# A change to a kernel

A Trainium2 kernel in Tile for eight cores. Each change is traced through the code before it is run; then its result is given, and at the end why.

## The inputs

From the reference program:

~~~python
kernel_name = 'mk_adj_preln_d1_adj_r2_febfc6'
_drawn_inputs = setup_float32
def setup_float32(seed: int=0):
    np.random.seed(seed)
    _w = jnp.asarray
    def _rec_inputs():
        import jax
        import jax.numpy as jnp
        _gk = jax.random.key(0)
        x = -0.0005207 + 1.001 * jax.random.normal(jax.random.fold_in(_gk, 1), (4096, 128), jnp.float32)
        _w = (1.0 + jnp.arange(4096, dtype=jnp.float32)) ** (-0.5)
        _w = _w / _w.mean()
        _pij = jnp.clip(0.000976562 * _w[:, None] * _w[None, :], 0.0, 1.0)
        _a = jax.random.uniform(jax.random.fold_in(_gk, 2), (4096, 4096)) < _pij
        _a = jnp.logical_or(_a, jnp.eye(4096, dtype=bool))
        _af = _a.astype(jnp.float32)
        adj = _af
        return (x, adj)
    x, adj = _rec_inputs()
    def _L0_gnn_setup():
        import jax, jax.numpy as jnp
        import numpy as np
        EPS = 1e-08
        NEG = -10000000000.0
        def _l2norm(v):
            n = jnp.sqrt(jnp.sum(v * v, axis=-1, keepdims=True))
            return v / jnp.maximum(n, EPS)
        key = jax.random.key(0)
        k1, k2, k3 = jax.random.split(key, 3)
        N, M, D = (4096, 4096, 128)
        x = jax.random.normal(k1, (N, D), dtype=jnp.float32)
        y = jax.random.normal(k2, (M, D), dtype=jnp.float32)
        adj = (jax.random.uniform(k3, (N, M)) < 0.02).astype(jnp.float32)
        adj = adj.at[jnp.arange(N), jnp.arange(N) % M].set(1.0)
        return {'x': x, 'y': y, 'adj': adj}
    _L0_gnn_all = _L0_gnn_setup()
    _L0_gnn_in = {k: v for k, v in _L0_gnn_all.items() if k in ('y',)}
    del _L0_gnn_all
    return {'x': x, 'adj': adj, 'L0_gnn_y': _L0_gnn_in['y']}
def setup_float32(seed=0):
    import zlib
    import numpy as np
    out = dict(_drawn_inputs(seed))
    spreads = {}
    factors = {}
    for name, (base, spread) in spreads.items():
        noise = np.random.default_rng([zlib.crc32(name.encode()), seed]).standard_normal(out[name].shape)
        drawn = base * np.exp(spread * noise) if base else spread * noise
        out[name] = jnp.asarray(drawn.astype(out[name].dtype))
    for name, factor in factors.items():
        out[name] = (out[name] * factor).astype(out[name].dtype)
    return out
def setup_inputs():
    return {k: jnp.asarray(v).astype(jnp.bfloat16) for k, v in setup_float32(0).items()}
~~~

## The kernel

This version passes the check below.

~~~python
import math
from concourse import mybir
from concourse.libnrt import PhysicalAddress, get_dma_mask_from_physical, logical_to_physical_core_id
from concourse.masks import make_identity
BF = mybir.dt.bfloat16
F32 = mybir.dt.float32
ALU = mybir.AluOpType
ACTF = mybir.ActivationFunctionType
N, D, R = 4096, 128, 8
Q = N // R
J = Q // 128
T = N // 128
NY = 4
TY = T // NY
NA = 8
TA = T // NA
GROUPS = (((0, 2), (2, 2), (4, 4)), ((0, 2), (2, 2), (4, 4)))
LAST = 3
TINY = 2.0 ** -60
def input_shard_spec():
    return {
        "x": (("core_a", "core_b", "hbm"), None),
        "adj": (("core_a", "core_b", "hbm"), None),
    }
def kernel(tc, ins, outs):
    nc = tc.nc
    with (
        tc.sbuf_pool(name="const", bufs=1) as cp,
        tc.sbuf_pool(name="work", bufs=10) as wp,
        tc.psum_pool(name="ps_acc", bufs=1) as pacc,
        tc.psum_pool(name="ps_s", bufs=3) as pss,
        tc.psum_pool(name="ps_m", bufs=2) as psm,
    ):
        with tc.manual_schedule():
            body(tc, nc, ins["x"], ins["adj"], ins["L0_gnn_y"], outs[0], cp, wp, pacc, pss, psm)
def body(tc, nc, x, adj, y, out, cp, wp, pacc, pss, psm):
    x_sb = cp.tile([128, J, D], BF, name="x_sb")
    kT = [cp.tile([128, 1, TY * 128], BF, name=f"kT{c}") for c in range(NY)]
    adjT = [cp.tile([128, TA, Q], BF, name=f"adjT{c}") for c in range(NA)]
    yb = [cp.tile([128, TY, D + 1], BF, name=f"yb{c}") for c in range(NY)]
    nc.sync.dma_start(out=x_sb[:].rearrange("p (h i) d -> p h i d", h=2),
                      in_=x[:, :].rearrange("(h p i) d -> p h i d", h=2, p=128))
    for c in range(NY):
        nc.sync.dma_start_transpose(out=kT[c][:], in_=y[c * TY * 128:(c + 1) * TY * 128, :])
    for a in range(NA):
        nc.sync.dma_start_transpose(out=adjT[a][:], in_=adj[:, a * TA * 128:(a + 1) * TA * 128])
    nc.scalar.preload_act_table_set("natural_log_exp_and_others")
    zeros = cp.tile([128, Q], BF, name="zeros")
    nc.vector.memset(zeros[:], 0.0)
    every = [[cp.tile([128, n, 2, D], BF, name=f"every{h}{k}") for k, (_, n) in enumerate(GROUPS[h])] for h in range(2)]
    mine = [e[0][:, 0] for e in every]
    for e in every[0]:
        nc.vector.memset(e[:], 0.0)
    ident = cp.tile([128, 128], BF, name="ident")
    make_identity(nc, ident[:])
    ones = cp.tile([128, 1], BF, name="ones")
    nc.gpsimd.memset(ones[:], 1.0)
    mean_w = cp.tile([128, 128], BF, name="mean_w")
    nc.gpsimd.memset(mean_w[:], TINY / N)
    fall = cp.tile([128, D + 1], BF, name="fall")
    nc.gpsimd.memset(fall[:, D:D + 1], 2.0 * TINY)
    ln_half = cp.tile([128, 1], F32, name="ln_half")
    nc.gpsimd.memset(ln_half[:], -math.log(2.0))
    half = cp.tile([128, TY], F32, name="half")
    nc.gpsimd.memset(half[:], -0.5)
    for c in range(NY):
        nc.gpsimd.memset(yb[c][:, :, D:D + 1], 2.0)
    for e in every[1]:
        nc.gpsimd.memset(e[:], 0.0)
    st = cp.tile([128, J, 6], F32, name="st")
    mv = cp.tile([128, J, 2], F32, name="mv")
    veps = cp.tile([128, J], F32, name="veps")
    vs = cp.tile([128, J], F32, name="vs")
    ss = cp.tile([128, J], F32, name="ss")
    lnq = cp.tile([128, J], F32, name="lnq")
    rq = cp.tile([128, J], F32, name="rq")
    rstd = cp.tile([128, J], F32, name="rstd")
    cc = cp.tile([128, J, D], BF, name="cc")
    cs = cp.tile([128, J, D], BF, name="cs")
    qn = cp.tile([128, J, D], BF, name="qn")
    qT = cp.tile([128, 2, 128, 2], BF, name="qT")
    sq = [cp.tile([128, TY * 128], BF, name=f"sq{c}") for c in range(NY)]
    misc = pacc.tile([128, 512], F32, name="misc")
    ssk, ymb = misc[:, 0:T], misc[:, 128:128 + D]
    ssm = cp.tile([128, T], F32, name="ssm")
    rk = cp.tile([128, T], F32, name="rk")
    banks = [pacc.tile([128, 512], F32, name=f"acc{h}") for h in range(2)]
    accA, accB = (b[:, 0:2 * (D + 1)].rearrange("p (i d) -> p i d", i=2) for b in banks)
    acc = [accA[:, 0], accA[:, 1], accB[:, 0], accB[:, 1]]
    base = cp.tile([128, J, D], F32, name="base")
    ysum = cp.tile([128, TA, D], F32, name="ysum")
    ysumb = cp.tile([128, TA, D], BF, name="ysumb")
    z = cp.tile([128, J], F32, name="z")
    zd = cp.tile([128, J, 128], BF, name="zd")
    r = cp.tile([128, J], F32, name="r")
    yps, ss_, es, ps_ = {}, {}, {}, {}
    def warm(n):
        w = pss.tile([128, Q], F32, name="s_ps", tag="s")
        for _ in range(n):
            nc.tensor.matmul(w[:], zeros[:, 0:128], zeros[:], start=True, stop=True)
    def square(c, eng, lo=0, hi=TY):
        s = slice(lo * 128, hi * 128)
        eng.tensor_mul(sq[c][:, s], kT[c][:, 0, s], kT[c][:, 0, s])
    def key_sums(c, lo=0, hi=TY):
        for u in range(lo, hi):
            t = c * TY + u
            nc.tensor.matmul(ssk[:, t:t + 1], sq[c][:, u * 128:(u + 1) * 128], ones[:], start=True, stop=True)
    def key_norms(c, lo=0, hi=TY):
        s = slice(c * TY + lo, c * TY + hi)
        nc.vector.tensor_scalar(ssm[:, s], ssk[:, s], 1e-16, 1.0 / 65536.0, ALU.max, ALU.mult)
        nc.gpsimd.tensor_tensor(rk[:, s], ssm[:, s], half[:, 0:hi - lo], ALU.pow)
    def y_transpose(c, lo=0, hi=TY):
        if lo == 0 and c < 2:
            yps[c] = psm.tile([128, TY, 128], BF, name="yps", tag="m")
        elif lo == 0:
            yps[c] = banks[c - 2][:].bitcast(BF).rearrange("p (u d) -> p u d", u=TY)
        for u in range(lo, hi):
            nc.tensor.transpose(yps[c][:, u, :], kT[c][:, 0, u * 128:(u + 1) * 128], ident[:])
    def y_evac(c):
        nc.vector.tensor_copy(yb[c][:, :, 0:D], yps[c][:, :, :])
    def sum_y(c, i):
        v = yb[c][:, i * TA:(i + 1) * TA, 0:D]
        if c == 0 and i == 0:
            nc.gpsimd.tensor_copy(ysum[:], v)
        else:
            nc.gpsimd.tensor_add(ysumb[:] if c == NY - 1 and i else ysum[:], ysum[:], v)
    warm(8)
    for h in range(2):
        for j in (2 * h, 2 * h + 1):
            nc.vector.bn_stats(st[:, j, :], x_sb[:, j, :])
        for j in (2 * h, 2 * h + 1):
            nc.vector.bn_aggr(mv[:, j, :], st[:, j, :])
        for j in (2 * h, 2 * h + 1):
            nc.vector.tensor_scalar(cc[:, j, :], x_sb[:, j, :], mv[:, j, 0:1], 0.0, ALU.subtract, ALU.max)
            if j < 3:
                nc.scalar.activation(cs[:, j, :], cc[:, j, :], ACTF.Square, accum_out=ss[:, j:j + 1])
    nc.vector.tensor_scalar(vs[:], mv[:, :, 1], 1e-5, 1e-16, ALU.add, ALU.mult)
    nc.vector.scalar_tensor_tensor(cs[:, 3, :], cc[:, 3, :], 1.0, cc[:, 3, :], ALU.mult, ALU.mult, accum_out=ss[:, 3:4])
    h0 = TY // 2
    square(0, nc.gpsimd, 0, h0)
    nc.vector.tensor_max(ss[:], ss[:], vs[:])
    nc.scalar.activation(lnq[:], ss[:], ACTF.Ln, scale=65536.0)
    nc.scalar.activation(rq[:], lnq[:], ACTF.Exp, scale=-0.5)
    nc.vector.tensor_scalar_add(veps[:], mv[:, :, 1], 1e-5)
    square(0, nc.vector, h0, TY)
    y_transpose(0)
    key_sums(0, 0, h0)
    key_norms(0, 0, h0)
    y_transpose(1)
    warm(2)
    qps = [pss.tile([128, 2 * J, 128], BF, name="qps", tag="s") for _ in range(2)]
    nc.scalar.activation(qn[:, 1, :], cc[:, 1, :], ACTF.Copy, scale=rq[:, 1:2])
    for j in (0, 2, 3):
        nc.vector.tensor_scalar(qn[:, j, :], cc[:, j, :], rq[:, j:j + 1], None, ALU.mult)
    square(1, nc.vector, 0, h0)
    for j in range(J):
        nc.tensor.transpose(qps[j // 2][:, j % 2, :], qn[:, j, :], ident[:])
    nc.scalar.activation(qT[:, 0].rearrange("d p i -> d i p"), qps[0][:, 0:2], ACTF.Copy)
    nc.vector.tensor_copy(qT[:, 1], qps[1][:, 0:2].rearrange("d i p -> d p i"))
    key_sums(0, h0, TY)
    key_norms(0, h0, TY)
    square(1, nc.vector, h0, TY)
    y_transpose(2, 0, h0)
    nc.scalar.activation(rstd[:], veps[:], ACTF.Ln)
    nc.scalar.activation(rstd[:], rstd[:], ACTF.Exp, scale=-0.5, bias=ln_half[:])
    qTf = qT[:].rearrange("d h p i -> d (h p i)")
    def scores(t):
        pool, tag = (psm, "m") if t >= 4 and (t - 4) % 5 in (0, 4) else (pss, "s")
        s_ps = pool.tile([128, Q], F32, name="s_ps", tag=tag)
        u = t % TY
        nc.tensor.matmul(s_ps[:], kT[t // TY][:, 0, u * 128:(u + 1) * 128], qTf, start=True, stop=True)
        ss_[t] = s_ps
        es[t] = wp.tile([128, Q], BF, name="e")
        ps_[t] = wp.tile([128, 2, 128, 2], BF, name="p")
    def exps(t, h=None):
        q = slice(0, Q) if h is None else slice(h * 256, h * 256 + 256)
        nc.scalar.activation(es[t][:, q], ss_[t][:, q], ACTF.Exp, scale=rk[:, t:t + 1])
    def mask(t, h=None):
        q = slice(0, Q) if h is None else slice(h * 256, h * 256 + 256)
        nc.vector.tensor_mul(ps_[t][:].rearrange("k h p i -> k (h p i)")[:, q], es[t][:, q], adjT[t // TA][:, t % TA, q])
    def pv(t, hs=(0, 1)):
        for h in hs:
            for i in range(2):
                nc.tensor.matmul(acc[2 * h + i], ps_[t][:, h, :, i], yb[t // TY][:, t % TY, :],
                                 start=(t == 0 and i == 0), stop=(t == T - 1), skip_group_check=True)
    def residual(j):
        nc.vector.scalar_tensor_tensor(base[:, j, :], cc[:, j, :], rstd[:, j:j + 1], x_sb[:, j, :], ALU.mult, ALU.add)
    def empty_rows():
        for h, a in enumerate((accA, accB)):
            nc.vector.tensor_scalar(z[:, 2 * h:2 * h + 2], a[:, :, D], 1e-6, None, ALU.is_lt)
    def finish(j):
        nc.vector.scalar_tensor_tensor(mine[j // 2][:, j % 2], acc[j][:, 0:D], r[:, j:j + 1], base[:, j, :], ALU.mult, ALU.add)
    def step(t):
        scores(t)
        if t < T - LAST:
            exps(t)
    es[0] = wp.tile([128, Q], BF, name="e")
    ps_[0] = wp.tile([128, 2, 128, 2], BF, name="p")
    s0 = [pss.tile([128, Q], F32, name="s_ps", tag="s") for _ in range(2)]
    for h in range(2):
        nc.tensor.matmul(s0[h][:, 0:256], kT[0][:, 0, 0:128], qTf[:, h * 256:h * 256 + 256], start=True, stop=True)
        nc.scalar.activation(es[0][:, h * 256:h * 256 + 256], s0[h][:, 0:256], ACTF.Exp, scale=rk[:, 0:1])
    step(1)
    y_transpose(2, h0, TY)
    key_sums(1)
    step(2)
    step(3)
    y_transpose(3)
    y_evac(0)
    key_norms(1)
    y_evac(2)
    y_evac(3)
    sum_y(0, 0)
    sum_y(0, 1)
    done = 0
    ahead = 3
    for t in range(T - LAST):
        while ahead < min(T - 1, t + (4 if t < 3 else 5)):
            ahead += 1
            step(ahead)
        mask(t)
        if t == 1:
            y_evac(1)
        if t == 4:
            square(2, nc.vector)
        if t == 7:
            key_sums(2)
            key_norms(2)
            sum_y(1, 0)
            sum_y(1, 1)
        if t == 8:
            square(3, nc.vector)
        if t == 11:
            key_sums(3)
            key_norms(3)
            for c in (2, 3):
                for i in range(TY // TA):
                    sum_y(c, i)
        while done < t - (3 if t < 10 else 2 if t < 20 else 1) + 1:
            pv(done)
            done += 1
            if done == 16:
                empty_rows()
        if 12 <= t < 12 + J:
            residual(t - 12)
        if 20 <= t < 20 + J:
            nc.vector.tensor_scalar_mul(zd[:, t - 20, :], ident[:], z[:, t - 20:t - 19])
        if t == 26:
            for i in range(TA):
                nc.tensor.matmul(ymb, mean_w[:], ysumb[:, i], start=(i == 0), stop=(i == TA - 1))
        if t == 28:
            nc.vector.tensor_copy(fall[:, 0:D], ymb)
    for t in range(done, T - LAST):
        pv(t)
    def fallback(j):
        nc.tensor.matmul(acc[j], zd[:, j, :], fall[:], start=False, stop=False, skip_group_check=True)
    o = out[:, :].rearrange("(r h p i) d -> h p r i d", p=128, h=2, i=2)
    with tc.collective(replica_groups=[list(range(R))], shared_outs=[e[:] for ev in every for e in ev], sems=sum(map(len, GROUPS)),
                       alternate_barrier_sems=True) as cc_:
        for h in range(2):
            for t in range(T - LAST, T):
                exps(t, h)
        fallback(0)
        fallback(1)
        for t in range(T - LAST, T):
            mask(t, 0)
            pv(t, (0,))
        mask(T - 3, 1)
        nc.vector.reciprocal(r[:, 0:2], accA[:, :, D])
        mask(T - 2, 1)
        finish(0)
        mask(T - 1, 1)
        finish(1)
        fallback(2)
        fallback(3)
        for t in range(T - LAST, T):
            pv(t, (1,))
        nc.vector.reciprocal(r[:, 2:4], accB[:, :, D])
        finish(2)
        finish(3)
        for arm in tc.SwitchCoreId([mybir.EngineType.Pool, mybir.EngineType.SP], n=256):
            rank = arm.logical % R
            chip = [logical_to_physical_core_id(arm.logical - rank + i, arm.node_id_4, trn_type="TRN2") for i in range(R)]
            masks = [get_dma_mask_from_physical(p, chip[0]) for p in chip]
            sems = iter(cc_.sems)
            pieces = [(every[h][k], *g, next(sems)) for h in range(2) for k, g in enumerate(GROUPS[h])]
            if rank:
                to = PhysicalAddress.from_phys(chip[0])
                for h in range(2):
                    for e, first, n, sem in pieces[h * len(GROUPS[0]):][:len(GROUPS[h])]:
                        if first <= rank < first + n:
                            for i in range(2):
                                cc_.remote_dma(e[:, rank - first, i], mine[h][:, i], remote_sem=sem, pid=to.pnc, routing_id=to.rid,
                                               dma_engine_mask=masks[rank])
            else:
                cc_.wait_entry_barrier(synchronizes=[e[:, int(not first):] for e, first, *_ in pieces])
                for e, first, n, sem in pieces:
                    lo = int(not first)
                    cc_.wait_inc(sem, 2 * sum(m.bit_count() for m in masks[first + lo:first + n]), acquire=[e[:, lo:]])
                for h in range(2):
                    for e, first, n, sem in pieces[h * len(GROUPS[0]):][:len(GROUPS[h])]:
                        nc.sync.dma_start(out=o[h][:, first:first + n], in_=e[:])
~~~

## The check

Each version is built for the chip and then run in the instruction-level simulator with its race detector on. The run must end, and the outputs must be finite and agree with the reference within bounds. A version can fail by a data race, a semaphore race, a deadlock, NaN or inf, wrong values, a read of memory that it has not written, or a refusal by the build. The simulator fills memory that was never written with NaN and refuses most reads of bytes that still belong to an earlier tile. Tile gives a tile its slot at its first write; tiles of one tag take their slots in the order in which the code first writes them, while other ready work may be reordered; a deadlock over slots is found when the kernel is built.

## Change 1, to the kernel above

~~~diff
--- before.py
+++ after.py
@@ -15,7 +15,7 @@
 NA = 8
 TA = T // NA
 GROUPS = (((0, 2), (2, 2), (4, 4)), ((0, 2), (2, 2), (4, 4)))
-LAST = 3
+LAST = 4
 TINY = 2.0 ** -60
 def input_shard_spec():
     return {
@@ -80,8 +80,11 @@
     qn = cp.tile([128, J, D], BF, name="qn")
     qT = cp.tile([128, 2, 128, 2], BF, name="qT")
     sq = [cp.tile([128, TY * 128], BF, name=f"sq{c}") for c in range(NY)]
+    kn = cp.tile([128, LAST, D], BF, name="kn")
+    knT = cp.tile([128, LAST * 128], BF, name="knT")
     misc = pacc.tile([128, 512], F32, name="misc")
     ssk, ymb = misc[:, 0:T], misc[:, 128:128 + D]
+    kn_ps = misc[:, 256:512].bitcast(BF)
     ssm = cp.tile([128, T], F32, name="ssm")
     rk = cp.tile([128, T], F32, name="rk")
     banks = [pacc.tile([128, 512], F32, name=f"acc{h}") for h in range(2)]
@@ -168,13 +171,14 @@
         pool, tag = (psm, "m") if t >= 4 and (t - 4) % 5 in (0, 4) else (pss, "s")
         s_ps = pool.tile([128, Q], F32, name="s_ps", tag=tag)
         u = t % TY
-        nc.tensor.matmul(s_ps[:], kT[t // TY][:, 0, u * 128:(u + 1) * 128], qTf, start=True, stop=True)
+        keys = kT[t // TY][:, 0, u * 128:(u + 1) * 128] if t < T - LAST else knT[:, (t - T + LAST) * 128:(t - T + LAST + 1) * 128]
+        nc.tensor.matmul(s_ps[:], keys, qTf, start=True, stop=True)
         ss_[t] = s_ps
         es[t] = wp.tile([128, Q], BF, name="e")
         ps_[t] = wp.tile([128, 2, 128, 2], BF, name="p")
     def exps(t, h=None):
         q = slice(0, Q) if h is None else slice(h * 256, h * 256 + 256)
-        nc.scalar.activation(es[t][:, q], ss_[t][:, q], ACTF.Exp, scale=rk[:, t:t + 1])
+        nc.scalar.activation(es[t][:, q], ss_[t][:, q], ACTF.Exp, scale=rk[:, t:t + 1] if t < T - LAST else 1.0)
     def mask(t, h=None):
         q = slice(0, Q) if h is None else slice(h * 256, h * 256 + 256)
         nc.vector.tensor_mul(ps_[t][:].rearrange("k h p i -> k (h p i)")[:, q], es[t][:, q], adjT[t // TA][:, t % TA, q])
@@ -212,6 +216,8 @@
     y_evac(3)
     sum_y(0, 0)
     sum_y(0, 1)
+    sum_y(2, 0)
+    sum_y(2, 1)
     done = 0
     ahead = 3
     for t in range(T - LAST):
@@ -233,14 +239,19 @@
         if t == 11:
             key_sums(3)
             key_norms(3)
-            for c in (2, 3):
-                for i in range(TY // TA):
-                    sum_y(c, i)
+            nc.gpsimd.tensor_mul(kn[:], yb[3][:, TY - LAST:, 0:D], rk[:, T - LAST:].unsqueeze(2).broadcast_to([128, LAST, D]))
+            sum_y(3, 0)
+            sum_y(3, 1)
         while done < t - (3 if t < 10 else 2 if t < 20 else 1) + 1:
             pv(done)
             done += 1
             if done == 16:
                 empty_rows()
+        if t == 17:
+            for u in range(LAST):
+                nc.tensor.transpose(kn_ps[:, u * 128:(u + 1) * 128], kn[:, u, :], ident[:])
+        if t == 19:
+            nc.vector.tensor_copy(knT[:], kn_ps)
         if 12 <= t < 12 + J:
             residual(t - 12)
         if 20 <= t < 20 + J:
@@ -248,7 +259,7 @@
         if t == 26:
             for i in range(TA):
                 nc.tensor.matmul(ymb, mean_w[:], ysumb[:, i], start=(i == 0), stop=(i == TA - 1))
-        if t == 28:
+        if t == T - LAST - 1:
             nc.vector.tensor_copy(fall[:, 0:D], ymb)
     for t in range(done, T - LAST):
         pv(t)
@@ -265,12 +276,13 @@
         for t in range(T - LAST, T):
             mask(t, 0)
             pv(t, (0,))
+        mask(T - 4, 1)
+        nc.vector.reciprocal(r[:, 0:2], accA[:, :, D])
         mask(T - 3, 1)
-        nc.vector.reciprocal(r[:, 0:2], accA[:, :, D])
+        finish(0)
         mask(T - 2, 1)
-        finish(0)
+        finish(1)
         mask(T - 1, 1)
-        finish(1)
         fallback(2)
         fallback(3)
         for t in range(T - LAST, T):
~~~

### Trace

1. The diff in order.
   - `LAST` goes from 3 to 4, so the main loop runs 28 trips and four tiles are finished inside the collective.
   - New SBUF tiles are `kn` [128,4,128] and `knT` [128,512], both bf16. `kn_ps` views columns 256:512 of PSUM bank `misc` as 512 bf16.
   - `scores` takes its stationary operand from `knT` for t ≥ 28.
   - `exps` uses scale 1.0 for t ≥ 28.
   - `sum_y(2, ·)` moves in front of the loop.
   - At t == 11, `kn` is made on GpSimd, then `sum_y(3, ·)` runs.
   - At t == 17 there are four transposes into `kn_ps`; at t == 19 a copy to `knT`.
   - The copy to `fall` moves from t == 28 to t == T-LAST-1 = 27.
   - The tail has four second-half masks, interleaved with the reciprocal and the finishes.

2. Does each loop event still occur? Trips are t = 0..27. The ymb matmul is at t == 26 and the `fall` copy at 27, the last trip; the old constant 28 would never have fired. `zd` is written at t = 20..23 and `residual` at 12..15. All occur, and `fallback(0)` comes after the loop. `done` reaches t from t = 20 on, so trip 27 has issued pv(0..26); `range(done, 28)` issues pv(27), and the tail issues 28..31 for both halves. No tile is skipped or doubled.

3. Do PSUM slots suffice with four scores left unread? Tag m (2 bufs) takes t = 4, 8, 9, 13, 14, 18, 19, 23, 24, 28, 29. Tag s (3 bufs) ends with 25, 26, 27, 30, 31. Trip 23 writes tile 28 in the slot of 23, trip 24 writes 29 in the slot of 24, trip 25 writes 30 in the slot of 25, and trip 26 writes 31 in the slot of 26. Each displaced tile had its `exps` issued in its own `step`, since 23..26 are below 28. The four waiting tiles hold two m slots and two of three s slots, and no further tile of either tag follows. For `e` and `p` with 10 bufs, tile 28 replaces tile 18 and 31 replaces 21; their masks and pvs come before the tail and wait on nothing in it. No slot cycle arises.

4. Who writes `kn`'s inputs? `yb[3][:, 4:8, 0:D]` comes from `y_evac(3)` before the loop. `rk[:, 28:32]` comes from `key_norms(3)`, whose pow covers 24:32 and stands just in front of the multiply on the same engine. Program order does not by itself order the Q7 cores, but Tile's dependency adds the wait, and both instructions cover the same partitions. The operands are SBUF only, legal for GpSimd. Shapes: [128,4,128] times rk [128,4] given a stride-0 last dim of 128. Mixed bf16 and fp32 inputs also occur in `sum_y`, which adds bf16 `v` to fp32 `ysum`.

5. Is the scale right? `ssk[:, t]` is a matmul with `sq` stationary, so its partition is the key index, as in `yb`. rk = (ss/65536)^-0.5 = 256/norm. The query scale is exp(-0.5·ln(65536·ss)) = 1/(256·norm). So kn·q is the cosine directly, and scale 1.0 matches. `kn` gains one more bf16 rounding, relative at most 2^-8 per element; over a 128-term sum of cosine size at most 1 the exponent shifts by a few thousandths at worst, on 4 of 32 tiles. The values agree.

6. Transposes: in is `kn[:, u, :]` [key, d], out is `kn_ps[:, u*128:(u+1)*128]` [d, key]. The slice is 256 fp32 = 1024 bytes = 512 bf16, equal to 4×128. Starts are multiples of 256 bytes and runs are even, so the two-slot word writes of a bf16 transpose, which the Trainium skill's PSUM page describes, land in place. Output dtype equals input dtype. `knT` slice (t-28)*128 gets keys of tile t, since u = 0 is local tile 4 of chunk 3, which is t = 28. Indices agree.

7. Does sharing the bank break an accumulation? The same page says such a transpose clears the bank's written bits. In `misc`, the `ssk` matmuls are single start/stop and the last are read by `key_norms(3)` at trip 11. The `ymb` group starts at trip 26 with its own start and runs four matmuls with no transposes among them. Trip 17 lies between, so no open group is cut. `accA` and `accB` are other banks.

8. Could PE and VectorE meet in that bank? VectorE reads `kn_ps` at trip 19; PE next writes `misc` at trip 26. Before, VectorE reads `ssk` at 11 and PE transposes at 17. These are separate instructions on one tile, and Tile's bank-level tracking makes a dependency for each pair. The race closes by that dependency, not by distance.

9. Is `knT` written before it is read? The copy is emitted at trip 19; scores(28) is emitted at trip 23. PE waits for VectorE, whose copy waits for PE's transposes at 17, which wait for GpSimd's multiply at 11. The multiply waits only for work emitted earlier. All arrows go backward in emission order, so there is no cycle.

10. The `sum_y` order is now chunks 0, 2, 1, 3. The initial copy is still (0,0), and the bf16 result is written at (3,1), which is still last and precedes trip 26. `sum_y(2)` reads `yb[2]`, filled by `y_evac(2)` a few lines above.

11. Tail: masks for h = 0 on 28..31 are each followed by pv on bank A. For h = 1 the calls are T-4, T-3, T-2, T-1: four, all before `pv(t, (1,))`. The reciprocal of `accA` follows the four A-half pvs and the fallbacks; finish(0) and finish(1) follow it; meanwhile PE works on `accB`, another bank. `es` halves are both written by `exps(t, h)` before the masks. The semaphores, pieces and remote sends are unchanged.

12. Space: `kn` and `knT` add 2 KiB per partition; `adjT` at 32 KiB is the largest holder and the pools stay far below 208 KiB. PSUM remains 1+2+3+2 = 8 banks.

13. Weighing: no fault was followed to a failure. The riskiest new access is the bf16 transpose into the shared bank `misc`, closed by no group being open there at trip 17 and by the `ymb` group's own `start=(i == 0)`. A smaller doubt is whether the builder takes the `unsqueeze(2).broadcast_to` view and the bitcast of a sliced bank. The forecast is a pass.

Verdict before the run: it passes the check (chance of passing: 87 in 100).

### Result

The version passed the check.

## Why change 1 passed

A near version read memory that it had not written, or went out of bounds:

~~~text
concourse.bass_interp.WorkerFailure: Worker process crashed during simulation: 1 (exit code 1), 2 (exit code 1), 3 (exit code 1), 4 (exit code 1), 5 (exit code 1), 6 (exit code 1), 7 (exit code 1), 8 (exit code 1)
Worker 1 raised RuntimeError: Attempt to read data for sbuf tensor fall_162 (id: 33) accessed memory that's partially uninitialized
(The other workers' errors are in this exception's `raised`, and on stderr.)
~~~

From that version to this one:

~~~diff
--- before.py
+++ after.py
@@ -217,4 +217,6 @@
     sum_y(0, 0)
     sum_y(0, 1)
+    sum_y(2, 0)
+    sum_y(2, 1)
     done = 0
     ahead = 3
@@ -239,7 +241,6 @@
             key_norms(3)
             nc.gpsimd.tensor_mul(kn[:], yb[3][:, TY - LAST:, 0:D], rk[:, T - LAST:].unsqueeze(2).broadcast_to([128, LAST, D]))
-            for c in (2, 3):
-                for i in range(TY // TA):
-                    sum_y(c, i)
+            sum_y(3, 0)
+            sum_y(3, 1)
         while done < t - (3 if t < 10 else 2 if t < 20 else 1) + 1:
             pv(done)
@@ -259,5 +260,5 @@
             for i in range(TA):
                 nc.tensor.matmul(ymb, mean_w[:], ysumb[:, i], start=(i == 0), stop=(i == TA - 1))
-        if t == 28:
+        if t == T - LAST - 1:
             nc.vector.tensor_copy(fall[:, 0:D], ymb)
     for t in range(done, T - LAST):
@@ -276,10 +277,11 @@
             mask(t, 0)
             pv(t, (0,))
+        mask(T - 4, 1)
+        nc.vector.reciprocal(r[:, 0:2], accA[:, :, D])
         mask(T - 3, 1)
-        nc.vector.reciprocal(r[:, 0:2], accA[:, :, D])
+        finish(0)
         mask(T - 2, 1)
-        finish(0)
+        finish(1)
         mask(T - 1, 1)
-        finish(1)
         fallback(2)
         fallback(3)
~~~

The easiest break is `fall`. `fallback(j)` uses `fall[:]`, all 129 columns, as a moving operand. Column 128 comes from `nc.gpsimd.memset(fall[:, D:D + 1], 2.0 * TINY)`, and columns 0 to 127 only from `nc.vector.tensor_copy(fall[:, 0:D], ymb)`. With `LAST = 4` the loop is `range(28)`, so its last trip is 27. The near version kept `if t == 28:`, which never holds. The copy is therefore not traced, and the build has no write of those 128 columns to order before `fallback(0)`. Its message, a read of `fall_162` that is "partially uninitialized", fits: one column written, 128 not. Here `if t == T - LAST - 1:` holds at trip 27, after the `ymb` matmuls of trip 26 and before `fallback(0)`. In the kernel with `LAST = 3` the last trip was 28, so the constant protected it there.

The rule is the check's own: a version can fail by a read of memory that it has not written. The loop bound comes from the code.

The near version also had no `mask(T - 4, 1)`, so the second half of `ps_[28]` had no mask before `pv(t, (1,))`. The run stopped before showing that (not run). This version has the mask.

The shared bank `misc` holds too: the transposes at trip 17 fall between the last `ssk` matmuls at trip 11 and the `ymb` group at trip 26.

On a chip. No chip run of this version is shown, and a pass in the simulator leaves that open.

The trace in hindsight. The forecast was right. Step 2 decided it: "the old constant 28 would never have fired" is what the near run's message shows, and the step places the copy at the last trip, 27, before `fallback(0)`. Step 11 counts the four second-half masks, which closes the near version's other gap. Recounted: tiles 28 and 29 take the m slots of 23 and 24, 30 and 31 the s slots of 25 and 26; `kn` and `knT` add 2 KiB; PSUM is 8 banks. The doubt in step 13 about the `broadcast_to` view and the bitcast of a sliced bank rested on unseen builder behaviour; the pass settles it for the build.

To carry over. When a change shortens an unrolled loop whose body has work tied to literal trip numbers, check that each number still lies in the range, and that peeled tiles each get every half of their masks before the matmuls that read them.
